# A change to a kernel

A Trainium2 kernel in raw Bass. Each change is traced through the code before it is run; then its result is given, and at the end why.

## The inputs

The reference program's inputs, by name, type and shape:

~~~text
L0_attn_X: float32 [8, 256, 256]
L0_attn_Wq: float32 [256, 256]
L0_attn_bq: float32 [256]
L0_attn_Wk: float32 [256, 256]
L0_attn_bk: float32 [256]
L0_attn_Wv: float32 [256, 256]
L0_attn_bv: float32 [256]
L0_attn_Wo: float32 [256, 256]
L0_attn_bo: float32 [256]
L0_ffn_gate_w: float32 [14, 256]
L0_ffn_cls_w: float32 [14, 256]
L0_ffn_extra_scale: float32 [14]
L0_ffn_extra_bias: float32 [14]
L0_ffn_wg: float32 [14, 176, 256]
L0_ffn_wu: float32 [14, 176, 256]
L0_ffn_wd: float32 [14, 256, 176]
L0_ffn_sg: float32 [352, 256]
L0_ffn_su: float32 [352, 256]
L0_ffn_sd: float32 [256, 352]
L0_c: float32 [8, 256]
L0_wmod: float32 [256, 1536]
~~~

## The kernel

This version passes the check below. Parts that the changes do not touch are left out, as marked.

~~~python
from contextlib import ExitStack
import concourse.bass as bass
import concourse.mybir as mybir
import numpy as np
F32, F32R, I32, U32 = mybir.dt.float32, mybir.dt.float32r, mybir.dt.int32, mybir.dt.uint32
ACT = mybir.ActivationFunctionType
ALU = mybir.AluOpType
AX = mybir.AxisListType
ds = bass.ds
P = 128
BATCH, SEQ, HID = 8, 256, 256
HEADS, HDIM = 16, 16
T = BATCH * SEQ
TILES = T // P
TPB = SEQ // P
KC = HID // P
EXPERTS, INTER, SHARED = 14, 176, 352
HALF = INTER // 2
HPAD = 96
BLOCKS = (2 * T + EXPERTS * (P - 1)) // P
SLOTS = BLOCKS * P
EARLY_SUMS = BATCH - 2
assert 4 * (EARLY_SUMS + 1) <= BLOCKS
CHUNK = 512
CT = CHUNK // P
CHUNKS = T // CHUNK
TABLE_PARTS = 4
PARTS = 3 * HDIM
STACK = PARTS + 2
ROWS_OF = 64
PAIRS = HEADS // 2
STACKS = 4
LEAD = 23
MOVED = 6 * 16
EPS = 1e-5
HEAD = 4
ROUTED = 6
SHARED_ROWS = [P, P, SHARED - 2 * P]
X_CHUNKS = ((0, 2), (2, 4), (4, 8), (8, 16))
X_CHUNK_OF = (0, 1, 2, 2, 3, 3, 3, 3)
def adaln_block(nc, x_d, bqk_d, wq_d, wk_d, wv_d, bv_d, wo_d, bo_d, route_d, escale_d, ebias_d,
                wgu_d, wd_d, sgu_d, sd_d, ct_d, wmod_d, out_d):
    mod_scr = nc.dram_tensor("mod_scr", (BATCH, 4 * HID), F32, kind="Internal").ap()
    h2_rows = nc.dram_tensor("h2_rows", (T, HID), F32, kind="Internal").ap()
    chosen = nc.dram_tensor("chosen", (1 + 2 * T + SLOTS, HID), F32, kind="Internal").ap()
    ctx = ExitStack()
    phase1, phase2 = ExitStack(), ExitStack()
    def sb(name, shape, dt=F32, where=None):
        return (where or ctx).enter_context(nc.sbuf_tensor(name, shape, dt))
    def flag(name):
        return ctx.enter_context(nc.semaphore(name))
    with ctx:
        x = sb("x", [P, TILES, HID])
        h2 = sb("h2", [P, TILES, HID])
        ident = sb("ident", [P, P])
        with nc.sbuf_tensor("at_pos", [P, 2 * TILES, P], F32R) as at_pos:
            with nc.sbuf_tensor("in_block", [P, 2 * TILES, BLOCKS + 1], F32R) as in_block:
                pass
        mod3 = sb("mod3", [P, BATCH, 3, HID])
        gates = sb("gates", [P, BATCH, HID])
        stats = sb("stats", [P, TILES, 6])
        mv = sb("mv", [P, TILES, 2])
        rstd = sb("rstd", [P, TILES])
        neghalf = sb("neghalf", [P, TILES])
        route_w = sb("route_w", [P, KC, 2 * EXPERTS])
        sd = sb("sd", [P, 3, HID])
        h2Ta = sb("h2Ta", [P, KC, T // 2])
        lg = sb("lg", [P, TILES, 2 * EXPERTS])
        escale = sb("escale", [P, EXPERTS])
        ebias = sb("ebias", [P, EXPERTS])
        def sb1(name, shape, dt=F32):
            return sb(name, shape, dt, phase1)
        stacks = [sb1(f"{side}st{i}", [P, PAIRS, SEQ], F32R) for i in range(STACKS) for side in "qk"]
        qst, kst = stacks[0::2], stacks[1::2]
        probs = sb1("probs", [P, 8, TPB, SEQ])
        vst = [sb1(f"vst{i}", [P, TPB, HEADS, 32]) for i in range(3)]
        wq, wk, wv, wo = (sb1(n, [P, KC, HID]) for n in ("wq", "wk", "wv", "wo"))
        wmod = probs[:].rearrange("p j t q -> p (j t q)")[:, 0:KC * 6 * HID].rearrange("p (k n) -> p k n", k=KC)
        ct = sb1("ct", [P, KC, BATCH])
        esc = sb1("esc", [P, KC, BATCH])
# ... lines 81 to 89 left out
        bob = sb1("bob", [P, HID])
        z1 = sb1("z1", [P, TPB, HID])
        hT = [sb1(f"hT{i}", [P, KC, SEQ]) for i in range(2)]
        qk_hi = sb1("qk_hi", [P, 4, SEQ], F32R)
        qk_lo = sb1("qk_lo", [P, 4, SEQ], F32R)
        mx = [sb1(f"mx{i}", [P, TPB, HEADS]) for i in range(2)]
        mrow = sb1("mrow", [HEADS, 2, SEQ], F32R)
        OT = sb1("OT", [P, 4, SEQ])
        rs = sb1("rs", [P, TPB, HEADS])
        On = sb1("On", [P, TPB, HID])
        OnT = sb1("OnT", [P, KC, SEQ])
        att = sb1("att", [P, TPB, HID])
        phase1.close()
        def sb2(name, shape, dt=F32):
            return sb(name, shape, dt, phase2)
        sgT = [sb2(f"sgT{i}", [P, 3, CHUNK]) for i in range(2)]
        sup = [sb2(f"sup{i}", [P, CHUNK]) for i in range(2)]
        phase3 = ExitStack()
        h2Tb = sb("h2Tb", [P, KC, T // 2], F32, phase3)
        sgu = sb("sgu", [P, KC, 2 * SHARED], F32, phase3)
        phase3.close()
        hb = [sb2(f"hb{i}", [P, HID]) for i in range(4)]
        hbT = [sb2(f"hbT{i}", [P, KC, P]) for i in range(2)]
        bsil = [sb2(f"bsil{i}", [P, INTER]) for i in range(2)]
        hg = [sb2(f"hg{i}", [P, 2, HPAD]) for i in range(2)]
        hgT = [sb2(f"hgT{i}", [HPAD, 2, P]) for i in range(2)]
        ob = [sb2(f"ob{i}", [P, HID]) for i in range(4)]
        wgu = sb2("wgu", [P, KC, EXPERTS, 2 * INTER])
        wd = sb2("wd", [HPAD, 2, EXPERTS, HID])
        zsh = sb2("zsh", [P, TILES, HID])
        r3 = [sb2(f"r{i}", [P, TILES, EXPERTS]) for i in range(7)]
        c1 = [sb2(f"c{i}", [P, TILES]) for i in range(5)]
        iotaf = sb2("iotaf", [P, EXPERTS])
        masks = sb2("masks", [P, TILES + 1, EXPERTS], F32R)
        tri = sb2("tri", [P, P], F32R)
        ones = sb2("ones", [P, P], F32R)
        before = sb2("before", [P, EXPERTS + 1, EXPERTS])
        posn = sb2("posn", [P, P])
        destn = sb2("destn", [P, 2, TILES])
        padn = sb2("padn", [P, BLOCKS])
        destf = sb2("destf", [P, BLOCKS])
        blk = sb2("blk", [P, 4, EXPERTS])
        blki = sb2("blki", [P, EXPERTS], I32)
        cend = sb2("cend", [P, EXPERTS + 1])
        bnum = sb2("bnum", [P, BLOCKS + 1])
        bcmp = sb2("bcmp", [P, BLOCKS, EXPERTS])
        ends = bcmp[:, 0:EXPERTS + 1, :]
        eidf = sb2("eidf", [P, BLOCKS])
        eid = sb2("eid", [P, BLOCKS], I32)
        slotf = sb2("slotf", [P, 2, TILES])
        sloti = sb2("sloti", [P, 2, TILES], I32)
        slot_block = sb2("slot_block", [P, 2, TILES])
        slot_pos = sb2("slot_pos", [P, 2, TILES])
        tokf = sb2("tokf", [P, BLOCKS])
        tok = sb2("tok", [P, BLOCKS], U32)
        dest = sb2("dest", [P, BLOCKS], U32)
        wsel = sb2("wsel", [P, 2, TILES])
        picked = wgu[:].rearrange("p k e n -> p (k e n)")[:, 0:TILES * 2 * HID].rearrange("p (c t d) -> p c t d", t=TILES, c=2)
        phase2.close()
        bank = [ctx.enter_context(nc.psum_tensor(f"bank{i}", [P, 512], F32)) for i in range(8)]
        ST, SM, PV = bank[0:2], bank[2:4], bank[4]
        A, B, C = bank[5], bank[6], bank[7]
        MOD_ROWS = (bank[0], bank[1], bank[4])
        GATE_UP, DOWN, COUNTS, TABLE = (bank[0:2], bank[4:6]), bank[6:8], bank[2], bank[3]
        ROWS, GU, PROD, OUT = bank[0:2], bank[2:4], bank[4:6], bank[6:8]
        def h2T(k, tokens):
            half = (h2Ta, h2Tb)[tokens.start // (T // 2)]
            return half[:, k, tokens.start % (T // 2):(tokens.stop - 1) % (T // 2) + 1]
# ... lines 158 to 163 left out
        ffn_w_in = flag("ffn_w_in")
# ... lines 165 to 180 left out
        q_hi, q_lo, k_hi, k_lo, v_done = flag("q_hi"), flag("q_lo"), flag("k_hi"), flag("k_lo"), flag("v_done")
        moved_q, moved_k = flag("moved_q"), flag("moved_k")
        psMax, max_done = flag("psMax"), flag("max_done")
        psM, m_hi, m_lo = flag("psM"), flag("m_hi"), flag("m_lo")
        mrow_in = flag("mrow_in")
        psS, exp_done = flag("psS"), flag("exp_done")
        psPV, pv_evac = flag("psPV"), flag("pv_evac")
        psOT, rs_done, on_done = flag("psOT"), flag("rs_done"), flag("on_done")
        psOnT, onT_evac = flag("psOnT"), flag("onT_evac")
        psWo, wo_evac = flag("psWo"), flag("wo_evac")
        ga_done, x1_done = flag("ga_done"), flag("x1_done")
        stat2_step, rstd2_done, z2_done, h2_step = flag("stat2_step"), flag("rstd2_done"), flag("z2_done"), flag("h2_step")
        h2_done = flag("h2_done")
        psT2, h2T_done = flag("psT2"), flag("h2T_done")
        ps_r, r_evac = flag("ps_r"), flag("r_evac")
        ps_gu, gu_evac, sg_mul = flag("ps_gu"), flag("gu_evac"), flag("sg_mul")
        ps_dn, z_evac = flag("ps_dn"), flag("z_evac")
        route_step, route_silu, route_exp = flag("route_step"), flag("route_silu"), flag("route_exp")
        masks_done, ps_cnt, slots_known, iota_step = flag("masks_done"), flag("ps_cnt"), flag("slots_known"), flag("iota_step")
        table_step = flag("table_step")
        tables_done, ps_table, rows_known, h2_out = flag("tables_done"), flag("ps_table"), flag("rows_known"), flag("h2_out")
        hb_in = [flag(f"hb_in{r}") for r in range(4)]
        ob_out = [flag(f"ob_out{r}") for r in range(4)]
        psRows, hbT_done, psGU, bsil_done = flag("psRows"), flag("hbT_done"), flag("psGU"), flag("bsil_done")
        hg_done, psProd, hgT_done, psOut, ob_done = flag("hg_done"), flag("psProd"), flag("hgT_done"), flag("psOut"), flag("ob_done")
        pads_done, wd_pads_done = flag("pads_done"), flag("wd_pads_done")
        picked_in = [flag(f"picked_in{q}") for q in range(4)]
        weighted, summed, gated = flag("weighted"), flag("summed"), flag("gated")
        sum_step, result_done, stored_out = flag("sum_step"), flag("result_done"), flag("stored_out")
        ahead = [gu_evac, hbT_done, hg_done, ob_done, psOut, psProd, hgT_done, psGU, ps_dn, z_evac]
        block = ctx.enter_context(nc.Block())
        LAST = BATCH - 1
        def after(eng, done, n):
            if n > 0:
                eng.wait_ge(done, n)
        def move_part(eng, stack, split, i, done):
            for e in range(2):
                row = ROWS_OF * e + HDIM * i
                eng.dma_start(stack[row:row + HDIM].bitcast(F32),
                              split[:, e, :].bitcast(F32)).then_inc(done, 16)
        def gate_times_up(eng, j):
            c, m = j // 3, j % 3
            rows = SHARED_ROWS[m]
            eng.wait_ge(gu_evac, HEAD + 2 * (j + 1))
            if j > 0:
                eng.wait_ge(sg_mul, j)
            eng.tensor_tensor(sgT[c % 2][0:rows, m, :], sgT[c % 2][0:rows, m, :], sup[j % 2][0:rows, :], ALU.mult
                              ).then_inc(sg_mul, 1)
        def blocks(eng, body):
            for n in range(BLOCKS):
                batch = n // 4 - 1
                body(n, n % 4, BLOCKS - 1 - n, batch if 0 <= batch < EARLY_SUMS else None)
        @block.sync
        def _(sp):
# ... lines 235 to 237 left out
            def load_x(q):
                first, last = X_CHUNKS[q]
                sp.dma_start(x[:, first:last, :], x_d[first * P:last * P, :].rearrange("(t p) d -> p t d", p=P)
                             ).then_inc(x_in[q], 16)
# ... lines 242 to 249 left out
            def move_queries(b):
                after(sp, psS, HEADS * (b - STACKS + 1))
                sp.wait_ge(q_hi, 2 * (b + 1))
                for i in (1, 2):
                    move_part(sp, qst[b % STACKS], qk_hi[:, 0:2], i, moved_q)
                sp.wait_ge(q_lo, 2 * (b + 1))
                move_part(sp, qst[b % STACKS], qk_lo[:, 0:2], 0, moved_q)
            def move_keys(b):
                after(sp, psS, HEADS * (b - STACKS + 1))
                sp.wait_ge(keys_set, min(b + 1, STACKS))
                sp.wait_ge(k_hi, 2 * (b + 1))
                for i in (0, 1):
                    move_part(sp, kst[b % STACKS], qk_hi[:, 2:4], i, moved_k)
                sp.wait_ge(k_lo, 2 * (b + 1))
                move_part(sp, kst[b % STACKS], qk_lo[:, 2:4], 2, moved_k)
            def place_maxima(b):
                for done, part in ((m_hi, 0), (m_lo, 1)):
                    sp.wait_ge(done, b + 1)
                    for e in range(2):
                        row = ROWS_OF * e + PARTS + part
                        sp.dma_start(qst[b % STACKS][row:row + 1].bitcast(F32),
                                     mrow[PAIRS * e:PAIRS * (e + 1), part, :].bitcast(F32)).then_inc(mrow_in, 16)
            def store_h2(b):
                sp.wait_ge(h2_done, b + 1)
                sp.dma_start(h2_rows[b * SEQ:(b + 1) * SEQ, :].rearrange("(t p) d -> p t d", p=P),
                             h2[:, b * TPB:(b + 1) * TPB, :]).then_inc(h2_out, 16)
            move_queries(0)
# ... lines 277 to 317 left out
            for r in range(4):
                sp.wait_ge(ob_out[r], 16 * ((BLOCKS - r + 3) // 4))
            n = TILES // 4
            for q in range(4):
# ... lines 322 to 331 left out
        def _(pe):
            def modulation_columns():
                for n in range(2 * KC):
                    for k in range(KC):
                        mm = pe.matmul(C[:, n * BATCH:(n + 1) * BATCH], wmod[:, k, n * P:(n + 1) * P], siluc[:, k, :],
                                       start=(k == 0), stop=(k == KC - 1))
                mm.then_inc(ps_cols, 1)
            def modulation_rows(n):
                for k in range(KC):
                    mm = pe.matmul(MOD_ROWS[n][0:BATCH, :], siluc[:, k, :], wmod[:, k, n * 512:n * 512 + 512],
                                   start=(k == 0), stop=(k == KC - 1))
                mm.then_inc(ps_mod, 1)
            def turn_tokens(b, out):
                pe.wait_ge(z1_done, (b + 1) * 2)
                for t in range(TPB):
                    for k in range(KC):
                        mm = pe.transpose(out[:, k * SEQ + t * P:k * SEQ + t * P + P], z1[:, t, k * P:k * P + P], ident[:])
                mm.then_inc(psT, 1)
            def project(b, w, out, c):
                for k in range(KC):
                    mm = pe.matmul(out[:, c * SEQ:(c + 1) * SEQ], w[:, k, c * P:c * P + P], hT[b % 2][:, k, :],
                                   start=(k == 0), stop=(k == KC - 1))
                return mm
            def project_q(b, c):
                if c == 0:
                    pe.wait_ge(hT_done, (b + 1) * 2)
                    after(pe, q_lo, 2 * min(b, 2))
                    if b >= 3:
                        pe.wait_ge(m_lo, b - 1)
                mm = project(b, wq, A, c)
                if c == 1:
                    mm.then_inc(psQ, 1)
            def project_k(b, c):
                if c == 0:
                    pe.wait_ge(hT_done, (b + 1) * 2)
                    after(pe, k_lo, 2 * min(b, 2))
                mm = project(b, wk, B, c)
                if c == 1:
                    mm.then_inc(psK, 1)
            def project_v(b, out, t):
                for k in range(KC):
                    mm = pe.matmul(out[:, t * HID:(t + 1) * HID], hT[b % 2][:, k, t * P:t * P + P], wv[:, k, :],
                                   start=(k == 0), stop=(k == KC - 1))
                if t == TPB - 1:
                    mm.then_inc(psV, 1)
# ... lines 377 to 388 left out
            def max_unit(m):
                max_half(m // HEADS, m % HEADS, 0)
                max_half(m // HEADS, m % HEADS, 1)
            def turn_maxima(b):
                pe.wait_ge(max_done, (b + 1) * HEADS)
                for qt in range(TPB):
                    mm = pe.transpose(A[0:HEADS, qt * P:(qt + 1) * P], mx[b % 2][:, qt, :], ident[:])
                mm.then_inc(psM, 1)
            def score_half(b, h, kt):
                e, pair = h % 2, h // 2
                if kt == 0:
                    if h == 0:
                        pe.wait_ge(mrow_in, 64 * (b + 1))
                    after(pe, exp_done, b * HEADS + h - 1)
                rows = slice(ROWS_OF * e, ROWS_OF * e + STACK)
                mm = pe.matmul(ST[e][:, kt * SEQ:(kt + 1) * SEQ], kst[b % STACKS][rows, pair, kt * P:kt * P + P],
                               qst[b % STACKS][rows, pair, :], start=True, stop=True)
                if kt == TPB - 1:
                    mm.then_inc(psS, 1)
# ... lines 408 to 419 left out
            def turn_output(b):
                pe.wait_ge(pv_evac, (b + 1) * 2)
                after(pe, wo_evac, b)
                pe.wait_ge(m_lo, min(b + 2, BATCH))
                after(pe, q_lo, 2 * min(b + 4, BATCH))
                for qt, out in enumerate((C, A)):
                    for g in range(4):
                        mm = pe.transpose(out[:, g * P:(g + 1) * P], OT[:, g, qt * P:qt * P + P], ident[:])
                    mm.then_inc(psOT, 1)
            def turn_back(b):
                pe.wait_ge(on_done, (b + 1) * 2)
                for t in range(TPB):
                    for k in range(KC):
                        mm = pe.transpose(C[:, k * SEQ + t * P:k * SEQ + t * P + P], On[:, t, k * P:k * P + P], ident[:])
                mm.then_inc(psOnT, 1)
            def project_out(b, t):
                if t == 0:
                    pe.wait_ge(onT_evac, b + 1)
                for k in range(KC):
                    mm = pe.matmul(C[:, t * HID:(t + 1) * HID], OnT[:, k, t * P:t * P + P], wo[:, k, :],
                                   start=(k == 0), stop=(k == KC - 1))
                if t == TPB - 1:
                    mm.then_inc(psWo, 1)
            def turn_second(b):
                pe.wait_ge(h2_done, b + 1)
                if b == 0:
                    pe.wait_ge(max_done, BATCH * HEADS)
                else:
                    pe.wait_ge(h2T_done, b)
                for k in range(KC):
                    for t in range(TPB):
                        mm = pe.transpose(SM[0][:, k * SEQ + t * P:k * SEQ + t * P + P], h2[:, b * TPB + t, k * P:k * P + P], ident[:])
                mm.then_inc(psT2, 1)
            def router(b):
                if b == 0:
                    pe.wait_ge(shared_w_in, 16 * 4)
                pe.wait_ge(h2T_done, b + 1)
                after(pe, r_evac, b)
                for t in range(TPB):
                    at = (b * TPB + t) * P
                    for k in range(KC):
                        mm = pe.matmul(SM[1][:, t * 2 * EXPERTS:(t + 1) * 2 * EXPERTS], h2T(k, slice(at, at + P)),
                                       route_w[:, k, :], start=(k == 0), stop=(k == KC - 1))
                mm.then_inc(ps_r, 1)
# ... lines 464 to 568 left out
            def gate_up(j, sides=(0, 1)):
# ... lines 570 to 572 left out
                if sides == (1,):
                    pass
                elif j < 2:
                    pe.wait_ge((exp_done, pv_evac)[j], BATCH * (HEADS, 2)[j])
# ... lines 577 to 586 left out
            def down(c):
                pe.wait_ge(sg_mul, 3 * (c + 1))
                if c == 0:
                    pe.wait_ge(wo_evac, BATCH)
                for half in range(2):
                    pe.wait_ge(z_evac, HEAD + 2 * (c - 1) + half + 1)
                    for t in range(2):
                        tok = (2 * half + t) * P
                        for m, rows in enumerate(SHARED_ROWS):
                            mm = pe.matmul(DOWN[half][:, t * HID:(t + 1) * HID], sgT[c % 2][0:rows, m, tok:tok + P],
                                           sd[0:rows, m, :], start=(m == 0), stop=(m == 2))
                    mm.then_inc(ps_dn, 1)
# ... lines 599 to 615 left out
            pe.wait_ge(tri_step, 3)
            pe.matmul(COUNTS[:, 0:(TILES + 1) * EXPERTS], tri[:], masks[:].rearrange("p t e -> p (t e)"), start=True, stop=False)
            for t in range(TILES):
                mm = pe.matmul(COUNTS[:, (t + 1) * EXPERTS:(TILES + 1) * EXPERTS], ones[:],
                               masks[:, t:t + 1, :].to_broadcast((P, TILES - t, EXPERTS)), start=False, stop=(t == TILES - 1))
            mm.then_inc(ps_cnt, 1)
            gate_up(7)
            gate_up(8)
            down(1)
            for j in range(9, 12):
                gate_up(j)
            for i in range(2 * TILES):
                if i % (2 * TILES // TABLE_PARTS) == 0:
                    pe.wait_ge(tables_done, 2 * (i * TABLE_PARTS // (2 * TILES) + 1))
                mm = pe.matmul(TABLE[:, 0:BLOCKS + 1], at_pos[:, i, :], in_block[:, i, :], start=(i == 0), stop=(i == 2 * TILES - 1))
            mm.then_inc(ps_table, 1)
            down(2)
            pe.wait_ge(z_evac, HEAD + 2 * (CHUNKS - 1))
            pe.wait_ge(ffn_w_in, 64)
            pe.wait_ge(pads_done, 2)
            pe.wait_ge(slots_known, 1)
            def turn_rows(n, r):
                u = r % 2
                pe.wait_ge(hb_in[r], n * 4 + 16 - 4 * r)
                pe.wait_ge(hbT_done, HEAD + n - 1)
                for k in range(KC):
                    mm = pe.transpose(ROWS[u][:, k * P:(k + 1) * P], hb[r][:, k * P:k * P + P], ident[:])
                mm.then_inc(psRows, 1)
            def expert(n):
                return pe.value_load(eid[0:1, ds(n, 1)], min_val=0, max_val=EXPERTS - 1)
            def expand(n, u, e):
                pe.wait_ge(hbT_done, HEAD + n + 1)
                pe.wait_ge(hg_done, HEAD + n - 1)
                for k in range(KC):
                    mm = pe.matmul(GU[u][:, 0:2 * INTER], hbT[u][:, k, :],
                                   wgu[:, k, ds(e, 1), :].rearrange("p o n -> p (o n)"), start=(k == 0), stop=(k == KC - 1))
                mm.then_inc(psGU, 1)
            def turn_product(n, u):
                pe.wait_ge(hg_done, HEAD + n + 1)
                pe.wait_ge(hgT_done, HEAD + n - 1)
                for s in range(2):
                    mm = pe.transpose(PROD[u][0:HPAD, s * P:(s + 1) * P], hg[u][:, s, :], ident[:])
                mm.then_inc(psProd, 1)
            def contract(n, u, e):
                pe.wait_ge(hgT_done, HEAD + n + 1)
                pe.wait_ge(ob_done, HEAD + n - 1)
                for s in range(2):
                    mm = pe.matmul(OUT[u][:, 0:HID], hgT[u][:, s, :],
                                   wd[:, s, ds(e, 1), :].rearrange("p o n -> p (o n)"), start=(s == 0), stop=(s == 1))
                mm.then_inc(psOut, 1)
            turn_rows(0, 0)
            turn_rows(1, 1)
            expand(0, 0, expert(0))
            def body(n, r, left, batch):
                u = r % 2
                if left >= 1:
                    e = expert(n + 1)
                if left >= 2:
                    turn_rows(n + 2, (r + 2) % 4)
                turn_product(n, u)
                if left >= 1:
                    expand(n + 1, 1 - u, e)
                contract(n, u, expert(n))
            blocks(pe, body)
            pe.wait_ge(ob_done, HEAD + BLOCKS)
            down(3)
        @block.scalar
        def _(act):
            act.dma_start(x[:, 0:2, :], x_d[0:2 * P, :].rearrange("(t p) d -> p t d", p=P)).then_inc(x_in[0], 16)
            act.dma_start(bqk[:], bqk_d).then_inc(bqk_in, 16)
            act.dma_start(wv[:], wv_d.rearrange("(k p) n -> p k n", p=P)).then_inc(wv_in, 16)
            act.dma_start(wo[:], wo_d.rearrange("(k p) n -> p k n", p=P)).then_inc(wo_in, 16)
            act.wait_ge(ct_in, 16)
            act.activation(esc[:], ct[:], ACT.Exp, scale=-1.0).then_inc(esc_done, 1)
            act.wait_ge(wq_in, 16)
            act.activation(wq[:], wq[:], ACT.Copy, scale=HDIM ** -0.5).then_inc(wq_scaled, 1)
            act.wait_ge(cols_done, 3)
            def modulate(b, turned):
                act.wait_ge(psT, b + 1)
                after(act, psV, b - 1)
                for k in range(KC):
                    act.activation(hT[b % 2][:, k, :], turned[:, k * SEQ:(k + 1) * SEQ], ACT.Identity,
                                   bias=sa[:, k, b:b + 1], scale=ca1[:, k, b:b + 1]).then_inc(hT_done, 1)
            def keep_q_hi(b):
                after(act, moved_q, MOVED * b)
                act.wait_ge(psQ, b + 1)
                for c in range(2):
                    act.activation(qk_hi[:, c, :], A[:, c * SEQ:(c + 1) * SEQ], ACT.Identity,
                                   bias=bqk[:, c:c + 1]).then_inc(q_hi, 1)
            def keep_k_hi(b):
                after(act, moved_k, MOVED * b)
                act.wait_ge(psK, b + 1)
                for c in range(2):
                    act.activation(qk_hi[:, 2 + c, :], B[:, c * SEQ:(c + 1) * SEQ], ACT.Identity,
                                   bias=bqk[:, 2 + c:3 + c]).then_inc(k_hi, 1)
            def keep_m_hi(b):
                after(act, mrow_in, 64 * b)
                act.wait_ge(psM, b + 1)
                act.activation(mrow[:, 0, :], A[0:HEADS, 0:SEQ], ACT.Copy, scale=-1.0).then_inc(m_hi, 1)
            def exponential(b, h):
                g, j = h // 4, h % 4
                act.wait_ge(psS, b * HEADS + (h + 1))
                if j == 0:
                    after(act, psPV, b * 4 + (g - 1))
                act.activation(probs[:, (g % 2) * 4 + j], ST[h % 2][:], ACT.Exp).then_inc(exp_done, 1)
            def keep_weighed(b, half):
                act.wait_ge(psPV, b * 4 + (2 * half + 2))
                after(act, psOT, b * 2)
                act.activation(OT[:, 2 * half:2 * half + 2, :], PV[:], ACT.Copy).then_inc(pv_evac, 1)
            def keep_turned_output(b):
                act.wait_ge(psOnT, b + 1)
                after(act, psWo, b)
                act.activation(OnT[:], C[:], ACT.Copy).then_inc(onT_evac, 1)
# ... lines 729 to 759 left out
            def keep_gate_up(j):
                c, m = j // 3, j % 3
                rows = SHARED_ROWS[m]
                act.wait_ge(ps_gu, j + 1)
                if m == 0:
                    act.wait_ge(ps_dn, HEAD + 2 * (c - 1))
                act.activation(sgT[c % 2][0:rows, m, :], GATE_UP[j % 2][0][0:rows, :], ACT.Silu).then_inc(gu_evac, 1)
                if j >= 2:
                    act.wait_ge(sg_mul, j - 1)
                act.activation(sup[j % 2][0:rows, :], GATE_UP[j % 2][1][0:rows, :], ACT.Copy).then_inc(gu_evac, 1)
            def keep_down(c):
                for half in range(2):
                    act.wait_ge(ps_dn, HEAD + c * 2 + half + 1)
                    act.activation(zsh[:, c * CT + 2 * half:c * CT + 2 * half + 2, :], DOWN[half][:], ACT.Copy).then_inc(z_evac, 1)
# ... lines 774 to 791 left out
            def keep_rows(n, u):
                act.wait_ge(psRows, n + 1)
                act.wait_ge(psGU, HEAD + n - 1)
                act.activation(hbT[u][:], ROWS[u][:, 0:HID], ACT.Copy).then_inc(hbT_done, 1)
            keep_rows(0, 0)
            keep_rows(1, 1)
            def body(n, r, left, batch):
                u = r % 2
                act.wait_ge(psGU, HEAD + n + 1)
                act.wait_ge(hg_done, HEAD + n - 1)
                act.activation(bsil[u][:], GU[u][:, 0:INTER], ACT.Silu).then_inc(bsil_done, 1)
                if left >= 2:
                    keep_rows(n + 2, u)
# ... lines 805 to 810 left out
        def _(dve):
            for i in range(2):
                dve.memset(kst[i][:].bitcast(F32), 1.0).then_inc(keys_set, 1)
            def statistics(b):
                tiles = range(b * TPB, (b + 1) * TPB)
                dve.wait_ge(x_in[X_CHUNK_OF[b]], 16)
                for t in tiles:
                    dve.bn_stats(stats[:, t, :], x[:, t, :]).then_inc(stat_step, 1)
                dve.wait_ge(stat_step, 4 * b + 2)
                for t in tiles:
                    dve.bn_aggr(mv[:, t, :], stats[:, t, :]).then_inc(stat_step, 1)
            statistics(0)
            dve.wait_ge(esc_done, 1)
            dve.wait_ge(ct_in, 16)
            dve.tensor_scalar(esc[:], esc[:], 1.0, None, ALU.add).then_inc(siluc_step, 1)
            dve.wait_ge(siluc_step, 1)
            dve.reciprocal(rec[:], esc[:]).then_inc(siluc_step, 1)
            dve.wait_ge(siluc_step, 2)
            dve.tensor_tensor(siluc[:], ct[:], rec[:], ALU.mult).then_inc(siluc_step, 1)
            def normalise(b):
                dve.wait_ge(rstd_done, b + 1)
                after(dve, psT, b)
                for t in range(TPB):
                    at = b * TPB + t
                    dve.tensor_scalar(z1[:, t, :], x[:, at, :], mv[:, at, 0:1], rstd[:, at:at + 1],
                                      ALU.subtract, ALU.mult).then_inc(z1_done, 1)
            def modulation_columns():
                dve.wait_ge(ps_cols, 1)
                dve.tensor_copy(sa[:].rearrange("p k b -> p (k b)"), C[:, 0:KC * BATCH]).then_inc(cols_done, 1)
                dve.tensor_scalar(ca1[:].rearrange("p k b -> p (k b)"), C[:, KC * BATCH:2 * KC * BATCH], 1.0, None,
                                  ALU.add).then_inc(cols_done, 1)
                dve.wait_ge(bqk_in, 16)
                dve.tensor_scalar(bqk[:, 0:2], bqk[:, 0:2], HDIM ** -0.5, None, ALU.mult).then_inc(cols_done, 1)
            def modulation_rows():
                dve.wait_ge(mod_raw, 3)
                for n, at in enumerate((2 * HID, 5 * HID)):
# ... lines 847 to 852 left out
                    dve.scalar_tensor_tensor(out=g, in0=sgn[:, n, :], scalar=-1.0, in1=g, op0=ALU.add, op1=ALU.mult
                                             ).then_inc(modr_done, 1)
                dve.tensor_scalar(modr[:, 4 * HID:5 * HID], modr[:, 4 * HID:5 * HID], 1.0, None, ALU.add).then_inc(modr_done, 1)
            def keep_q_lo(b):
                dve.wait_ge(q_hi, 2 * (b + 1))
                after(dve, moved_q, MOVED * b)
                for c in range(2):
                    dve.scalar_tensor_tensor(out=qk_lo[:, c, :], in0=A[:, c * SEQ:(c + 1) * SEQ], scalar=bqk[:, c:c + 1],
                                             in1=qk_hi[:, c, :].bitcast(F32), op0=ALU.add, op1=ALU.subtract).then_inc(q_lo, 1)
            def keep_k_lo(b):
                dve.wait_ge(k_hi, 2 * (b + 1))
                after(dve, moved_k, MOVED * b)
                for c in range(2):
                    dve.scalar_tensor_tensor(out=qk_lo[:, 2 + c, :], in0=B[:, c * SEQ:(c + 1) * SEQ], scalar=bqk[:, 2 + c:3 + c],
                                             in1=qk_hi[:, 2 + c, :].bitcast(F32), op0=ALU.add, op1=ALU.subtract).then_inc(k_lo, 1)
            def keep_v(b, out):
                dve.wait_ge(psV, b + 1)
                after(dve, psPV, 4 * (b - 2))
                dve.tensor_tensor(vst[b % 3][:, :, :, 0:HDIM], out[:].rearrange("p (t h d) -> p t h d", t=TPB, h=HEADS),
                                  bvb[:].rearrange("p (o h d) -> p o h d", o=1, h=HEADS).to_broadcast((P, TPB, HEADS, HDIM)),
                                  ALU.add).then_inc(v_done, 1)
            def max_unit(m):
                b, h = m // HEADS, m % HEADS
                e, pair = h % 2, h // 2
                if h == 0:
                    after(dve, psM, b - 1)
                dve.wait_ge(psMax, m + 1)
                at = PAIRS * e + pair
                dve.tensor_reduce(mx[b % 2][:, :, at], SM[e][:].rearrange("p (t k) -> p t k", t=TPB),
                                  AX.X, ALU.max).then_inc(max_done, 1)
            def keep_m_lo(b):
                dve.wait_ge(m_hi, b + 1)
                after(dve, mrow_in, 64 * b)
                dve.scalar_tensor_tensor(out=mrow[:, 1, :], in0=A[0:HEADS, 0:SEQ], scalar=-1.0, in1=mrow[:, 0, :].bitcast(F32),
                                         op0=ALU.mult, op1=ALU.subtract).then_inc(m_lo, 1)
            def statistics2(b):
                dve.wait_ge(x1_done, b + 1)
                first, last = b * TPB, (b + 1) * TPB
                for t in range(first, last):
                    dve.bn_stats(stats[:, t, :], x[:, t, :]).then_inc(stat2_step, 1)
                dve.wait_ge(stat2_step, first + last)
                for t in range(first, last):
                    dve.bn_aggr(mv[:, t, :], stats[:, t, :]).then_inc(stat2_step, 1)
            def normalise2(b):
                dve.wait_ge(rstd2_done, 2 * b + 2)
                for t in range(b * TPB, (b + 1) * TPB):
                    dve.tensor_scalar(h2[:, t, :], x[:, t, :], mv[:, t, 0:1], rstd[:, t:t + 1],
                                      ALU.subtract, ALU.mult).then_inc(z2_done, 1)
            def weighed_by_sum(b):
                for qt, turned in enumerate((C, A)):
                    dve.wait_ge(psOT, b * 2 + (qt + 1))
                    heads = turned[:].rearrange("p (h d) -> p h d", h=HEADS)
                    dve.reciprocal(rs[:, qt, :], heads[:, :, HDIM]).then_inc(rs_done, 1)
                    dve.wait_ge(rs_done, b * 2 + (qt + 1))
                    if qt == 0:
                        after(dve, psOnT, b)
                    dve.tensor_tensor(On[:, qt, :].rearrange("p (h d) -> p h d", h=HEADS), heads[:, :, 0:HDIM],
                                      rs[:, qt, :].rearrange("p (h o) -> p h o", o=1).to_broadcast((P, HEADS, HDIM)),
                                      ALU.mult).then_inc(on_done, 1)
            def keep_attention(b):
                dve.wait_ge(psWo, b + 1)
                after(dve, x1_done, b)
                dve.tensor_tensor(att[:], C[:].rearrange("p (t d) -> p t d", t=TPB),
                                  bob[:].rearrange("p (o d) -> p o d", o=1).to_broadcast((P, TPB, HID)), ALU.add
                                  ).then_inc(wo_evac, 1)
            def residual(b):
                dve.wait_ge(modb_in[b % 2], (b // 2 + 1) * 32)
                dve.wait_ge(wo_evac, b + 1)
                dve.tensor_tensor(att[:], att[:], mod3[:, b:b + 1, 0, :].to_broadcast((P, TPB, HID)), ALU.mult).then_inc(ga_done, 1)
                dve.wait_ge(ga_done, b + 1)
                tiles = x[:, b * TPB:(b + 1) * TPB, :]
                dve.tensor_tensor(tiles, att[:], tiles, ALU.add).then_inc(x1_done, 1)
            def modulate2(b):
                tiles = h2[:, b * TPB:(b + 1) * TPB, :]
                dve.wait_ge(z2_done, TPB * (b + 1))
                dve.wait_ge(h2_done, b)
                dve.tensor_tensor(tiles, tiles, mod3[:, b:b + 1, 2, :].to_broadcast((P, TPB, HID)), ALU.mult).then_inc(h2_step, 1)
                dve.wait_ge(h2_step, b + 1)
                dve.tensor_tensor(tiles, tiles, mod3[:, b:b + 1, 1, :].to_broadcast((P, TPB, HID)), ALU.add).then_inc(h2_done, 1)
            def keep_turned(b):
                dve.wait_ge(psT2, b + 1)
                dve.tensor_copy(h2T(slice(0, KC), slice(b * SEQ, (b + 1) * SEQ)), SM[0][:].rearrange("p (k t) -> p k t", k=KC)).then_inc(h2T_done, 1)
            def keep_logits(b):
                dve.wait_ge(ps_r, b + 1)
                dve.tensor_copy(lg[:, b * TPB:(b + 1) * TPB, :], SM[1][:, 0:TPB * 2 * EXPERTS].rearrange("p (t e) -> p t e", t=TPB)
                                ).then_inc(r_evac, 1)
# ... lines 939 to 1026 left out
            def step(ins):
                steps[0] += 1
                ins.then_inc(route_step, 1)
                dve.wait_ge(route_step, steps[0])
            def rows(v):
                return v[:].rearrange("p (t o) -> p t o", o=1).to_broadcast((P, TILES, EXPERTS))
            def cols(v):
                return v.rearrange("p (o e) -> p o e", o=1).to_broadcast((P, TILES, EXPERTS))
# ... lines 1035 to 1047 left out
            step(dve.tensor_tensor(weight, prob, cols(escale[:]), ALU.mult))
            step(dve.tensor_scalar(weight, weight, 1.0, None, ALU.add))
            dve.wait_ge(iota_step, 10)
            for onehot in (first_of, second_of):
# ... lines 1052 to 1061 left out
            dve.wait_ge(ps_cnt, 1)
            step(dve.tensor_scalar(blk[:, 0, :], COUNTS[:, TILES * EXPERTS:(TILES + 1) * EXPERTS], float(P - 1), None, ALU.add))
            step(dve.tensor_copy(blki[:], blk[:, 0, :]))
            step(dve.tensor_scalar(blki[:], blki[:], 7, None, ALU.logical_shift_right))
            step(dve.tensor_copy(blk[:, 1, :], blki[:]))
            step(dve.tensor_tensor(ends, before[:], blk[:, 1:2, :].to_broadcast((P, EXPERTS + 1, EXPERTS)), ALU.mult))
            step(dve.tensor_reduce(cend[:], ends, AX.X, ALU.add))
            step(dve.tensor_scalar(blk[:, 2, :], cend[:, 0:EXPERTS], float(P), None, ALU.mult))
            step(dve.tensor_tensor(prob, COUNTS[:, 0:TILES * EXPERTS].rearrange("p (t e) -> p t e", e=EXPERTS), cols(blk[:, 2, :]), ALU.add))
            for choice, onehot in enumerate((first_of, second_of)):
                step(dve.tensor_tensor(tie, onehot, prob, ALU.mult))
                step(dve.tensor_reduce(slotf[:, choice, :], tie, AX.X, ALU.add))
            step(dve.tensor_copy(sloti[:], slotf[:]))
            step(dve.tensor_scalar(sloti[:], sloti[:], 7, None, ALU.logical_shift_right))
            step(dve.tensor_copy(slot_block[:], sloti[:]))
            step(dve.scalar_tensor_tensor(out=slot_pos[:], in0=slot_block[:], scalar=-float(P), in1=slotf[:], op0=ALU.mult, op1=ALU.add))
            wide = 2 * TILES // TABLE_PARTS
            def of_slots(v, i, n):
                return v.rearrange("p c t -> p (c t)")[:, i:i + wide].rearrange("p (i o) -> p i o", o=1).to_broadcast((P, wide, n))
            dve.wait_ge(iota_step, 10)
            for q in range(TABLE_PARTS):
                i = q * wide
                dve.tensor_tensor(in_block[:, i:i + wide, :], bnum[:].rearrange("p (o n) -> p o n", o=1).to_broadcast(
                    (P, wide, BLOCKS + 1)), of_slots(slot_block[:], i, BLOCKS + 1), ALU.is_equal).then_inc(table_step, 1)
                dve.tensor_tensor(at_pos[:, i:i + wide, :], posn[:].rearrange("p (o n) -> p o n", o=1).to_broadcast(
                    (P, wide, P)), of_slots(slot_pos[:], i, P), ALU.is_equal).then_inc(tables_done, 1)
                dve.wait_ge(table_step, q + 1)
                dve.tensor_tensor(in_block[:, i:i + wide, :], in_block[:, i:i + wide, :].bitcast(F32),
                                  of_slots(destn[:], i, BLOCKS + 1), ALU.mult).then_inc(tables_done, 1)
            step(dve.tensor_tensor(bcmp[:], cend[:, 1:EXPERTS + 1].rearrange("p (o e) -> p o e", o=1).to_broadcast((P, BLOCKS, EXPERTS)),
                                   bnum[:, 0:BLOCKS].rearrange("p (b o) -> p b o", o=1).to_broadcast((P, BLOCKS, EXPERTS)), ALU.is_le))
            step(dve.tensor_reduce(eidf[:], bcmp[:], AX.X, ALU.add))
            step(dve.tensor_scalar(eidf[:], eidf[:], float(EXPERTS - 1), None, ALU.min))
            dve.tensor_copy(eid[:], eidf[:]).then_inc(slots_known, 1)
            for choice, onehot in enumerate((first_of, second_of)):
                step(dve.tensor_tensor(tie, onehot, weight, ALU.mult))
                step(dve.tensor_reduce(wsel[:, choice, :], tie, AX.X, ALU.add))
            dve.wait_ge(ps_table, 1)
            step(dve.tensor_scalar(tokf[:], TABLE[:, 0:BLOCKS], -1.0, 0.0, ALU.add, ALU.max))
            step(dve.tensor_copy(tok[:], tokf[:]))
            step(dve.scalar_tensor_tensor(out=destf[:], in0=TABLE[:, 0:BLOCKS], scalar=0.0, in1=padn[:], op0=ALU.is_equal, op1=ALU.mult))
            step(dve.tensor_tensor(destf[:], destf[:], TABLE[:, 0:BLOCKS], ALU.add))
            dve.tensor_copy(dest[:], destf[:]).then_inc(rows_known, 1)
            dve.tensor_scalar(tok[:], tok[:], T - 1, None, ALU.bitwise_and).then_inc(rows_known, 1)
            dve.wait_ge(ps_gu, 3 * CHUNKS)
            for u in range(2):
                dve.memset(hg[u][:], 0.0).then_inc(pads_done, 1)
            dve.wait_ge(z_evac, HEAD + 2 * (CHUNKS - 1))
            def product(n, u):
                dve.wait_ge(bsil_done, n + 1)
                dve.wait_ge(psProd, HEAD + n - 1)
                dve.tensor_tensor(hg[u][:, :, 0:HALF], bsil[u][:].rearrange("p (s n) -> p s n", s=2),
                                  GU[u][:, INTER:2 * INTER].rearrange("p (s n) -> p s n", s=2), ALU.mult
                                  ).then_inc(hg_done, 1)
            def gate_shared(b):
                z = zsh[:, ds(b * TPB, TPB), :]
                dve.tensor_tensor(z, z, gates[:, ds(b, 1), :].to_broadcast((P, TPB, HID)), ALU.mult).then_inc(sum_step, 1)
            def add_shared(b):
                tiles = x[:, ds(b * TPB, TPB), :]
                dve.wait_ge(sum_step, b * 2 + 1)
                dve.tensor_tensor(tiles, tiles, zsh[:, ds(b * TPB, TPB), :], ALU.add).then_inc(sum_step, 1)
            product(0, 0)
            def body(n, r, left, batch):
                u = r % 2
                dve.wait_ge(psProd, HEAD + n + 1)
                dve.wait_ge(psOut, HEAD + n - 1)
                dve.tensor_copy(hgT[u][:], PROD[u][0:HPAD, 0:2 * P]).then_inc(hgT_done, 1)
                if left >= 1:
                    product(n + 1, 1 - u)
                if batch is not None and r == 1:
                    gate_shared(batch)
                if batch is not None and r == 3:
                    add_shared(batch)
                dve.wait_ge(psOut, HEAD + n + 1)
                if n >= 4:
                    dve.wait_ge(ob_out[r], n * 4 - 4 * r)
                dve.tensor_copy(ob[r][:], OUT[u][:, 0:HID]).then_inc(ob_done, 1)
            blocks(dve, body)
            def add(t):
                dve.wait_ge(gated, t + 1)
                dve.tensor_tensor(x[:, t, :], x[:, t, :], picked[:, 1, t, :], ALU.add).then_inc(result_done, 1)
# ... lines 1143 to 1155 left out
        def _(pool):
            pool.memset(ident[:], 0.0).then_inc(ident_step, 1)
            pool.wait_ge(ident_step, 1)
            pool.affine_select(out=ident[:], in_=ident[:], compare_op=ALU.not_equal, fill=1.0, base=0,
                               pattern=[[-1, P]], channel_multiplier=1).then_inc(ident_done, 1)
            pool.memset(neghalf[:], -0.5).then_inc(neghalf_set, 1)
            def deviation(b):
                pool.wait_ge(stat_step, 4 * (b + 1))
                tiles = slice(b * TPB, (b + 1) * TPB)
                pool.tensor_scalar(rstd[:, tiles], mv[:, tiles, 1], EPS, None, ALU.add).then_inc(rstd_step, 1)
                pool.wait_ge(rstd_step, b + 1)
                pool.tensor_tensor(rstd[:, tiles], rstd[:, tiles], neghalf[:, tiles], ALU.pow).then_inc(rstd_done, 1)
            def normalise(b):
                pool.wait_ge(rstd_done, b + 1)
                pool.wait_ge(psT, b)
                for t in range(b * TPB, (b + 1) * TPB):
                    pool.tensor_scalar(z1[:, t % TPB, :], x[:, t, :], mv[:, t, 0:1], rstd[:, t:t + 1],
                                       ALU.subtract, ALU.mult).then_inc(z1_done, 1)
# ... lines 1174 to 1179 left out
            def residual(b):
                pool.wait_ge(modb_in[b % 2], (b // 2 + 1) * 32)
                pool.wait_ge(wo_evac, b + 1)
                pool.tensor_tensor(att[:], att[:], mod3[:, b:b + 1, 0, :].to_broadcast((P, TPB, HID)), ALU.mult
                                   ).then_inc(ga_done, 1)
                pool.wait_ge(ga_done, b + 1)
                tiles = x[:, b * TPB:(b + 1) * TPB, :]
                pool.tensor_tensor(tiles, att[:], tiles, ALU.add).then_inc(x1_done, 1)
            def deviation2(b):
                tiles = slice(b * TPB, (b + 1) * TPB)
                pool.wait_ge(stat2_step, 4 * (b + 1))
                pool.tensor_scalar(rstd[:, tiles], mv[:, tiles, 1], EPS, None, ALU.add).then_inc(rstd2_done, 1)
                pool.wait_ge(rstd2_done, 2 * b + 1)
                pool.tensor_tensor(rstd[:, tiles], rstd[:, tiles], neghalf[:, tiles], ALU.pow).then_inc(rstd2_done, 1)
            def normalise2(b):
                pool.wait_ge(rstd2_done, 2 * b + 2)
                for t in range(b * TPB, (b + 1) * TPB):
                    pool.tensor_scalar(h2[:, t, :], x[:, t, :], mv[:, t, 0:1], rstd[:, t:t + 1],
                                       ALU.subtract, ALU.mult).then_inc(z2_done, 1)
            def modulate2(b):
                tiles = h2[:, b * TPB:(b + 1) * TPB, :]
                pool.wait_ge(z2_done, TPB * (b + 1))
                pool.tensor_tensor(tiles, tiles, mod3[:, b:b + 1, 2, :].to_broadcast((P, TPB, HID)), ALU.mult
                                   ).then_inc(h2_step, 1)
                pool.wait_ge(h2_step, b + 1)
                pool.tensor_tensor(tiles, tiles, mod3[:, b:b + 1, 1, :].to_broadcast((P, TPB, HID)), ALU.add
                                   ).then_inc(h2_done, 1)
# ... lines 1207 to 1220 left out
            pool.iota(iotaf[:].bitcast(I32), pattern=[[-1, EXPERTS]], base=EXPERTS, channel_multiplier=0).then_inc(iota_step, 1)
            pool.iota(bnum[:].bitcast(I32), pattern=[[1, BLOCKS + 1]], base=0, channel_multiplier=0).then_inc(iota_step, 1)
            pool.iota(posn[:].bitcast(I32), pattern=[[1, P]], base=0, channel_multiplier=0).then_inc(iota_step, 1)
            pool.iota(destn[:].bitcast(I32), pattern=[[T, 2], [P, TILES]], base=1, channel_multiplier=1).then_inc(iota_step, 1)
            pool.memset(tri[:].bitcast(F32), 0.0).then_inc(tri_step, 1)
            pool.memset(ones[:].bitcast(F32), 1.0).then_inc(tri_step, 1)
            pool.iota(padn[:].bitcast(I32), pattern=[[P, BLOCKS]], base=1 + 2 * T, channel_multiplier=1).then_inc(iota_step, 1)
            pool.wait_ge(iota_step, 5)
            pool.wait_ge(tri_step, 2)
            for number in (iotaf, bnum, posn, destn, padn):
                pool.tensor_copy(number[:], number[:].bitcast(I32)).then_inc(iota_step, 1)
            pool.affine_select(out=tri[:], in_=tri[:].bitcast(F32), compare_op=ALU.is_ge, fill=1.0, base=0,
                               pattern=[[-1, P]], channel_multiplier=1).then_inc(tri_step, 1)
            for j in range(6):
                gate_times_up(pool, j)
            pool.wait_ge(sg_mul, 6)
            pool.memset(wd[64:HPAD], 0.0).then_inc(wd_pads_done, 1)
            pool.wait_ge(wd_pads_done, 1)
            for j in range(6, 12):
                gate_times_up(pool, j)
            pool.wait_ge(ps_gu, 3 * CHUNKS)
            pool.wait_ge(rows_known, 2)
            pool.wait_ge(h2_out, 16 * BATCH)
            def gather(n):
                pool.indirect_dma_start(hb[n % 4][:], None, h2_rows, bass.IndirectOffsetOnAxis(ap=tok[:, n:n + 1], axis=0)
                                        ).then_inc(hb_in[n % 4], 16)
            for n in range(4):
                gather(n)
            for n in range(BLOCKS):
                if n + 4 < BLOCKS:
                    pool.wait_ge(psRows, n + 1)
                    gather(n + 4)
                pool.wait_ge(ob_done, HEAD + n + 1)
                pool.indirect_dma_start(chosen, bass.IndirectOffsetOnAxis(ap=dest[:, n:n + 1], axis=0), ob[n % 4][:], None
                                        ).then_inc(ob_out[n % 4], 16)
            for t in range(TILES):
                pool.wait_ge(summed, t + 1)
                pool.tensor_tensor(picked[:, 1, t, :], picked[:, 1, t, :], gates[:, t // TPB, :], ALU.mult).then_inc(gated, 1)
def kernel(**inputs):
    import concourse.bacc as bacc
    from concourse.bass_utils import run_bass_kernel_spmd
    a = {n.replace("L0_", ""): np.asarray(v) for n, v in inputs.items()}
    arrays = host_layout(a)
    nc = bacc.Bacc("TRN2", target_bir_lowering=False, num_devices=1)
    args = [nc.dram_tensor(n, v.shape, mybir.dt.from_np(v.dtype), kind="ExternalInput").ap() for n, v in arrays.items()]
    out = nc.dram_tensor("out", (T, HID), F32, kind="ExternalOutput").ap()
    adaln_block(nc, *args, out)
    result = run_bass_kernel_spmd(nc, [arrays], core_ids=[0])
    return result.results[0]["out"].reshape(BATCH, SEQ, HID)
def host_layout(a):
    c = np.ascontiguousarray
    def by_rows(v):
        return c(v.reshape(-1, PAIRS, 2, HDIM).transpose(0, 2, 3, 1).reshape(v.shape))
    return {
# ... lines 1275 to 1279 left out
        "in_escale": a["ffn_extra_scale"], "in_ebias": a["ffn_extra_bias"],
        "in_wgu": c(np.concatenate([a["ffn_wg"], a["ffn_wu"]], axis=1).transpose(2, 0, 1)),
        "in_wd": c(a["ffn_wd"].transpose(0, 2, 1)),
        "in_sgu": c(np.concatenate([a["ffn_sg"], a["ffn_su"]]).T),
# ... lines 1284 to 1287 left out
~~~

## The check

Each version is built for the chip and then run in the instruction-level simulator with its race detector on. The run must end, and the outputs must be finite and agree with the reference within bounds. A version can fail by a data race, a semaphore race, a deadlock, NaN or inf, wrong values, a read of memory that it has not written, or a refusal by the build. The simulator fills memory that was never written with NaN and refuses most reads of bytes that still belong to an earlier tile. The race detector takes semaphore waits and drains, with what follows from them, as order. Queue order serves between TensorE's matmuls and transposes, except in the row-tile case below; on another engine it does not order a compute instruction's write after an earlier compute instruction's read, whatever the distance. It also counts as data races, when nothing orders them, two engines on one PSUM bank and 32-partition quadrant, reads included; two matmuls from different row tiles of one tiling mode into one bank and quadrant; and two Pool instructions in which different Q7 cores both read or both write the same 16 partitions, the cores being counted from each operand's start partition. A wait on an engine's compute instruction covers its earlier compute instructions. Most reads of SBUF or PSUM bytes last written under another tensor's name are refused, padding included.

## Change 1, to the kernel above

~~~diff
--- before.py
+++ after.py
@@ -32,6 +32,7 @@
 STACKS = 4
 LEAD = 23
 MOVED = 6 * 16
+GATHERS = 8
 EPS = 1e-5
 HEAD = 4
 ROUTED = 6
@@ -56,6 +57,8 @@
         with nc.sbuf_tensor("at_pos", [P, 2 * TILES, P], F32R) as at_pos:
             with nc.sbuf_tensor("in_block", [P, 2 * TILES, BLOCKS + 1], F32R) as in_block:
                 pass
+        with nc.sbuf_tensor("gathered", [P, GATHERS, HID], F32) as gathered:
+            pass
         mod3 = sb("mod3", [P, BATCH, 3, HID])
         gates = sb("gates", [P, BATCH, HID])
         stats = sb("stats", [P, TILES, 6])
@@ -108,7 +111,7 @@
         h2Tb = sb("h2Tb", [P, KC, T // 2], F32, phase3)
         sgu = sb("sgu", [P, KC, 2 * SHARED], F32, phase3)
         phase3.close()
-        hb = [sb2(f"hb{i}", [P, HID]) for i in range(4)]
+        hb = [gathered[:, i, :] for i in range(GATHERS)]
         hbT = [sb2(f"hbT{i}", [P, KC, P]) for i in range(2)]
         bsil = [sb2(f"bsil{i}", [P, INTER]) for i in range(2)]
         hg = [sb2(f"hg{i}", [P, 2, HPAD]) for i in range(2)]
@@ -199,7 +202,7 @@
         masks_done, ps_cnt, slots_known, iota_step = flag("masks_done"), flag("ps_cnt"), flag("slots_known"), flag("iota_step")
         table_step = flag("table_step")
         tables_done, ps_table, rows_known, h2_out = flag("tables_done"), flag("ps_table"), flag("rows_known"), flag("h2_out")
-        hb_in = [flag(f"hb_in{r}") for r in range(4)]
+        hb_in = [flag(f"hb_in{r}") for r in range(GATHERS)]
         ob_out = [flag(f"ob_out{r}") for r in range(4)]
         psRows, hbT_done, psGU, bsil_done = flag("psRows"), flag("hbT_done"), flag("psGU"), flag("bsil_done")
         hg_done, psProd, hgT_done, psOut, ob_done = flag("hg_done"), flag("psProd"), flag("hgT_done"), flag("psOut"), flag("ob_done")
@@ -634,12 +637,12 @@
             pe.wait_ge(ffn_w_in, 64)
             pe.wait_ge(pads_done, 2)
             pe.wait_ge(slots_known, 1)
-            def turn_rows(n, r):
-                u = r % 2
-                pe.wait_ge(hb_in[r], n * 4 + 16 - 4 * r)
+            def turn_rows(n):
+                u, r = n % 2, n % GATHERS
+                pe.wait_ge(hb_in[r], 16 * (n // GATHERS + 1))
                 pe.wait_ge(hbT_done, HEAD + n - 1)
                 for k in range(KC):
-                    mm = pe.transpose(ROWS[u][:, k * P:(k + 1) * P], hb[r][:, k * P:k * P + P], ident[:])
+                    mm = pe.transpose(ROWS[u][:, k * P:(k + 1) * P], hb[r][:, k * P:(k + 1) * P], ident[:])
                 mm.then_inc(psRows, 1)
             def expert(n):
                 return pe.value_load(eid[0:1, ds(n, 1)], min_val=0, max_val=EXPERTS - 1)
@@ -663,15 +666,15 @@
                     mm = pe.matmul(OUT[u][:, 0:HID], hgT[u][:, s, :],
                                    wd[:, s, ds(e, 1), :].rearrange("p o n -> p (o n)"), start=(s == 0), stop=(s == 1))
                 mm.then_inc(psOut, 1)
-            turn_rows(0, 0)
-            turn_rows(1, 1)
+            turn_rows(0)
+            turn_rows(1)
             expand(0, 0, expert(0))
             def body(n, r, left, batch):
                 u = r % 2
                 if left >= 1:
                     e = expert(n + 1)
                 if left >= 2:
-                    turn_rows(n + 2, (r + 2) % 4)
+                    turn_rows(n + 2)
                 turn_product(n, u)
                 if left >= 1:
                     expand(n + 1, 1 - u, e)
@@ -1242,14 +1245,14 @@
             pool.wait_ge(rows_known, 2)
             pool.wait_ge(h2_out, 16 * BATCH)
             def gather(n):
-                pool.indirect_dma_start(hb[n % 4][:], None, h2_rows, bass.IndirectOffsetOnAxis(ap=tok[:, n:n + 1], axis=0)
-                                        ).then_inc(hb_in[n % 4], 16)
-            for n in range(4):
+                pool.indirect_dma_start(hb[n % GATHERS], None, h2_rows, bass.IndirectOffsetOnAxis(ap=tok[:, n:n + 1], axis=0)
+                                        ).then_inc(hb_in[n % GATHERS], 16)
+            for n in range(GATHERS):
                 gather(n)
             for n in range(BLOCKS):
-                if n + 4 < BLOCKS:
+                if n + GATHERS < BLOCKS:
                     pool.wait_ge(psRows, n + 1)
-                    gather(n + 4)
+                    gather(n + GATHERS)
                 pool.wait_ge(ob_done, HEAD + n + 1)
                 pool.indirect_dma_start(chosen, bass.IndirectOffsetOnAxis(ap=dest[:, n:n + 1], axis=0), ob[n % 4][:], None
                                         ).then_inc(ob_out[n % 4], 16)
~~~

### Trace

1. The diff, in order.
- `GATHERS = 8`: new constant.
- `gathered`, `[P, 8, 256]` F32, opened and closed just before `mod3`: it takes no lasting space and shares bytes with `at_pos` and `mod3`.
- `hb` becomes eight views of `gathered`. The four `sb2` tensors `hb0..hb3` go, so every later phase2 tensor changes address.
- `hb_in`: eight semaphores instead of four.
- `turn_rows(n)`: slot `n % 8`, wait `16 * (n // 8 + 1)`, bank `ROWS[n % 2]`.
- The calls of `turn_rows` lose their second argument.
- Pool gathers: 8 up front, then `gather(n + 8)` after `psRows >= n + 1`.

2. Constants. BLOCKS = (4096 + 14*127)//128 = 5874//128 = 45. `at_pos` is 32*128*4 = 16384 bytes, `in_block` 32*46*4 = 5888, `gathered` 8*1024 = 8192, `mod3` 8*3*1024 = 24576. With `at_pos` and `gathered` starting at the same address, `gathered` lies on the first half of `at_pos` and on batches 0 to 2 of `mod3`. `in_block`, 16384 bytes up, is not touched, and neither is `gates`, which follows `mod3`.

3. Can a gather overwrite `at_pos` before the PE has read it? The TABLE matmuls end with `mm.then_inc(ps_table, 1)`. DVE has `dve.wait_ge(ps_table, 1)` before its `rows_known` increments, and Pool has `pool.wait_ge(rows_known, 2)` before `gather(0)`. The count reaches 2 through `dest` and `tok`. The chain reaches all 32 matmuls, because a wait on the last covers the earlier ones. The same chain covers the DVE writes of `at_pos`, since `tables_done` precedes those matmuls. Ordered.

4. Are reads of `mod3` still pending then? `residual` and `modulate2` read it, ending in `h2_done`. Every batch's store waits `h2_done` in `store_h2`, and Pool waits `h2_out >= 16 * BATCH` = 128 before gathering. All `mod3` readers printed are finished. No later printed line reads it; the final stage uses `gates`.

5. Ring counts. Block 0: slot 0, wait 16. Block 7: slot 7, wait 16. Block 8: slot 0, wait 32, filled by `gather(8)` at Pool's n = 0 after `psRows >= 1`, so after `turn_rows(0)`. Block 20: slot 4, wait 48; its gather is issued at n = 12 after `psRows >= 13`, meaning block 12, the earlier user of slot 4, has been transposed. Block 44: slot 4, wait 16*6 = 96; slot 4 serves 4, 12, 20, 28, 36, 44, six gathers. Only one gather per semaphore is in flight, since the next one follows the transpose that waited for the full count. No semaphore race.

6. Can the deeper ring deadlock? At Pool n = 0 the wait is `psRows >= 1`, which needs only gather 0. Then `ob_done >= HEAD + 1` needs block 0's chain and `turn_rows(2)`, whose gather is already issued. At n = 36 the last gather (44) waits `psRows >= 37`, while PE has turned rows up to about 38 by then. Nothing circular.

7. Operands. `hb[r][:, k * P:(k + 1) * P]` slices a `[P, 256]` view to `[P, 128]`, start partition 0, into `ROWS[u]` columns k*128. `u = n % 2` equals the old `r % 2`. The bytes were written under the name `gathered`, the name that is read. Legal.

8. What does removing four `hb` tensors from phase2 move? Offsets from the end of `sup`, the point where `h2Tb` also begins: `h2Tb` is 2*1024*4 = 8192, bytes 0 to 8192. `sgu` is 2*704*4 = 5632, bytes 8192 to 13824. phase3 is then closed, so the phase2 tensors start at 0 again.
Before: hb 4096; hbT to 6144; bsil (2*704) to 7552; hg (2*768) to 9088; hgT (2*1024) to 11136; ob (4*1024) to 15232; `wgu` from 15232. That is above 13824, so `wgu` and `sgu` were disjoint.
After: hbT to 2048; bsil to 3456; hg to 4992; hgT to 7040; ob to 11136; `wgu` from 11136. Now `wgu` shares 11136 to 13824, 2688 bytes per partition, with `sgu`. In `sgu` that is offset 2944 on, which is k = 1 (starting at 2816) from column 32 to 703.

9. Is there an order between the DMA that fills `wgu` and the reads of `sgu`? `sgu` feeds `gate_up(j)` for j = 0 to 11 (body partly left out; it is the shared gate and up weight, and `ps_gu` counts those units). The last is `gate_up(11)`, before the TABLE matmuls. The `wgu` load is in left-out lines of the sync block, so its exact wait is not visible. The visible side: users of the phase3 area carry an explicit guard. DVE has `dve.wait_ge(ps_gu, 3 * CHUNKS)` before `memset(hg[u])`, and Pool has the same wait before the gathers into the old `hb`. `wgu` needed none while it was disjoint. It did need the end of its phase1 overlaps: relative to phase1's start it ran 31616 to 71040, across stacks and the front of `probs`, and those end before the shared FFN. PE's `pe.wait_ge(ffn_w_in, 64)` comes after `down(2)`, so it orders only expert reads after the load, not the load after `gate_up`.

10. Does some other printed wait force the load late? The `wd` pads are set after `sg_mul >= 6`, with `wd_pads_done`, a signal from the middle of the shared FFN. Even if a weight DMA waited for it, six of the twelve units would still be due to read `sgu`. The load of 39424 bytes per partition is meant to be hidden under the shared FFN, so a `ps_gu >= 12` guard on it is improbable. The Trainium skill's overview states that the engines run in parallel and synchronize only through semaphores, so without a wait that covers PE's reads of `sgu`, the load's place in the sync block does not order it after them.

11. Other shifts by 4096. Measured from phase1's start, `wd` moves to 66944..95616, across `probs`, `vst` and `wq`. `zsh` moves to 95616..112000, now also over part of `wq` and `wk`; its first writer `keep_down(0)` follows `down(0)`, which waits `wo_evac >= 8`, after all projections. `hbT`, `bsil`, `ob` and `hgT` are written after `psRows` or later PE increments, behind every `gate_up` on the in-order PE. `hg` keeps its `ps_gu` guard. The small iota and mask tensors move over other phase1 bytes whose guards are left out; undecided, and weaker than step 8.

12. Weighing. The new ring itself is sound. The fault met first is the unplanned overlap of `wgu` with `sgu`: a DMA write of the expert weights against PE reads of the shared weights, with no order expected between them. If the DMA lands early, values could spoil, but the missing order holds on every schedule. A data race is forecast; the remaining doubt is the unseen wait in front of the `wgu` load.

Verdict before the run: it fails with a data race (chance of passing: 14 in 100).

### Result

The version failed with a data race.

~~~text
RaceCondition: Single-core race (core 0)
WRITE(wgu) without proper synchronization with prior op READ(sgu) which is PE instruction #1106, but this WRITE is only synchronized with PE instructions through #1104. The current op is SDMA packets on HWDGE queue of SP (qSPDynamicHW) engines 0,1,2,3,4,5,6,7,8,9,10,11,12,13,14,15 (#168 on engine 0).
Prior Instruction I-1944 :  PE Matmult out=[dt.float32@bank1_set:[[512, 128], [1, 512]]] in=[dt.float32@h2Ta_set+1024:[[2048, 128], [1, 512]], dt.float32@sgu_set+1056:[[1408, 128], [1, 128]]] start_tensor_calc=False stop_tensor_calc=True tile_size=(128, 128) tile_position=(0, 0)  update:S[ps_gu]++1
Current Instruction I-310 :  SP DMACopy wait:S[x1_done]>=8 out=[dt.float32@wgu_set:[[9856, 128], [1, 4928]]] in=[dt.float32@in_wgu_set:[[4928, 128], [1, 4928]]] queue=qSPDynamicHW mode=Copy oob_is_err=True cce_op=AluOpType.bypass single_packet=False ant_dge_precooked=True  update:S[ffn_w_in]+=16
~~~

## Trying a fix

Step 8 found it, and step 9 the missing order. The READ at `sgu_set+1056` is `gate_up(0)`'s k = 1 up half, at bytes 12416 to 12928, above the new `wgu` start 11136. The WRITE waits only `x1_done >= 8`, reaching PE #1104, not #1106.

~~~diff
--- before.py
+++ after.py
@@ -113,4 +113,5 @@
         phase3.close()
         hb = [gathered[:, i, :] for i in range(GATHERS)]
+        sb2("hb_room", [P, 4 * HID])
         hbT = [sb2(f"hbT{i}", [P, KC, P]) for i in range(2)]
         bsil = [sb2(f"bsil{i}", [P, INTER]) for i in range(2)]
~~~

The 4096 bytes of `hb_room` stand where `hb0` to `hb3` stood, so `wgu` starts at 15232 again, above the end of `sgu` at 13824, and every later phase2 tensor regains its passing address. The space total is the old one. What remains new is `gathered` over `at_pos` and `mod3`, ordered by `ps_table`, `rows_known` and `h2_out`, and the ring of eight, whose counts hold. A left-out reader of `mod3` is the main doubt. Chance of passing: 91 in 100.

The patched version passed the check.

The run confirms that restoring the addresses ends the race and that `gathered` with eight slots passes in the simulator; the patched version was not run on a chip. The patch cures the fault, since `wgu` no longer shares bytes with `sgu`, and it adds no wait. It gives up the 4096 bytes per partition that the removed `hb` tensors freed. By the same sums, room of at least 2688 bytes directly before `wgu` would also clear `sgu`.

## Why change 1 failed

The deciding rule comes from the check and the message: conflicting accesses to the same bytes need an order. Before the change these lines were protected by layout alone, since the load of `wgu` began above the last byte of `sgu` and needed no wait for its readers. The Trainium skill's architecture overview calls unsynchronised access to the same memory a real hazard, so a chip could multiply by overwritten shared weights (not run).

The trace in hindsight. Step 8 decided it: its layout sums recount correctly, and step 9 found that no printed wait orders the load after `gate_up`. Steps 9 and 10 rested on left-out lines, guessing that a `ps_gu` guard was "improbable"; the message then showed the wait, `x1_done` at 8. The patched version keeps `gathered`, eight slots and the same gather loop, so the simulator accepts the ring of steps 3 to 7. What step 11 says of `wd`, `zsh` and the small tensors at the shifted addresses stays untested, because `hb_room` moves them back; it called the small tensors undecided and named no definite second fault.

To carry over. When tensors are taken out of a stack-allocated phase, recompute the start of each later tensor against every sibling phase sharing that base. A load that was safe only by being disjoint may have no wait for the readers it now lands on.
